# Two residual adapted linear layers, the second with top-two expert gating

A Trainium2 kernel in raw Bass, and a series of changes to it. Each change is traced through the code, then its result is given.

The kernel first loads, transposes and splits both layers' weights into high and low fp32r parts, one load `u` at a time: SP fetches into raw slots of `stage`, `outs` and `x_blocks`, Pool adds the identity diagonal, DVE transposes, ACT writes the high part, and DVE or Pool writes the low part. PE computes layer 0 into `acc0` and layer 1 into `acc1`, each as high and low products plus a low-rank term. Between the layers, a tile goes through the DRAM scratch `x1_scratch` to finish its transposition. After a prologue that overlaps weight preparation with the first tiles, every engine runs a loop over batches with two row tiles per trip. Every hand-over is ordered by explicit counting semaphores such as `w_turned`, `one_added`, `w_hi_done`, `w_lo_by_dve` and `w_lo_by_pool`.

## The inputs

The reference program's inputs, by name, type and shape:

~~~text
x: float32 [8, 256, 1024]
itok_B_0_23: int32 [8]
itok_B_0_7: int32 [8]
L0_cond_W: float32 [1024, 1024]
L0_cond_b: float32 [1024]
L0_cond_lora_As: float32 [32, 1024, 16]
L0_cond_lora_Bs: float32 [32, 16, 1024]
L1_cond_W: float32 [1024, 1024]
L1_cond_Wr: float32 [8, 1024]
L1_cond_A: float32 [8, 16, 1024]
L1_cond_B: float32 [8, 1024, 16]
~~~

## The kernel

This version passes the check below.

~~~python
from contextlib import ExitStack
import concourse.bass as bass
from concourse import mybir
F32 = mybir.dt.float32
F32R = mybir.dt.float32r
I32 = mybir.dt.int32
U32 = mybir.dt.uint32
ALU = mybir.AluOpType
ACT = mybir.ActivationFunctionType
P = 128
BANK = 512
LANG_BIAS = 5.0
SCALING = 32.0 / 16.0
def build(nc, x, adapter_ids, language_ids, w0, bias0, lora_a0, lora_b0, w1, w_router, lora_a1, lora_b1, out):
    BATCH, SEQ, D = x.shape
    SLOTS, _, R0 = lora_a0.shape
    E, R1, _ = lora_a1.shape
    O = w0.shape[0]
    TILES = BATCH * SEQ // P
    KT = D // P
    OT = O // P
    PER_BANK = BANK // P
    ER = E * R1
    AR = ER + E
    PIECES = 3
    PIECE = (O + 2 * R0) // PIECES
    PIECE1 = 4 * (-(-(O + AR) // (4 * PIECES)))
    assert SEQ == 2 * P and O == D and ER == P and KT == 2 * PER_BANK and 4 * R0 == 64 and PIECES * PIECE == O + 2 * R0
    assert D == 4 * KT * 32 and PIECE % 32 == 0 and (PIECES - 1) * PIECE1 < O and PIECE1 <= BANK
    x_rows = x.rearrange("b t d -> (b t) d")
    out_rows = out.rearrange("b t d -> (b t) d")
    a1_rows = lora_a1.rearrange("e r d -> (e r) d")
    x1_scratch = nc.dram_tensor("x1_scratch", (P, D), F32, kind="Internal").ap()
    ctx = ExitStack()
    with ctx:
        def sb(name, shape, dt=F32):
            return ctx.enter_context(nc.sbuf_tensor(name, shape, dt))
        def pb(name, shape):
            return ctx.enter_context(nc.psum_tensor(name, shape, F32))
        def sem(name):
            return ctx.enter_context(nc.semaphore(name))
        w0_hi, w0_lo = sb("w0_hi", [P, KT, O + 2 * R0], F32R), sb("w0_lo", [P, KT, O], F32R)
        a0 = w0_hi[:, :, O:O + 2 * R0]
        w1_hi, w1_lo = sb("w1_hi", [P, KT, O + AR], F32R), sb("w1_lo", [P, KT, O + AR], F32R)
        b1_hi, b1_lo = sb("b1_hi", [P, O], F32R), sb("b1_lo", [P, O], F32R)
        a0_raw = sb("a0_raw", [P, KT, R0])
        b0_raw = sb("b0_raw", [P, O])
        b0 = sb("b0", [P, O], F32R)
        x_blocks, x_turned_blocks = sb("x_blocks", [P, D]), sb("x_turned_blocks", [P, D])
        xT_hi, xT_lo = sb("xT_hi", [P, KT, P], F32R), sb("xT_lo", [P, KT, P], F32R)
        x1_turned_rows, x1_turned_blocks = sb("x1_turned_rows", [P, D]), sb("x1_turned_blocks", [P, D])
        x1T_hi, x1T_lo = sb("x1T_hi", [P, KT, P], F32R), sb("x1T_lo", [P, KT, P], F32R)
        outs = sb("outs", [P, 2, O])
        stage = sb("stage", [P, 2, D])
        h_part = sb("h_part", [P, R0])
        h_nat = sb("h_nat", [P, R0])
        h_stack = sb("h_stack", [P, 4, 32])
        hT = sb("hT", [P, P], F32R)
        h1_nat = sb("h1_nat", [P, ER])
        logits = sb("logits", [P, E])
        top = sb("top", [P, 8])
        top_index = sb("top_index", [P, 8], U32)
        top_index_f = sb("top_index_f", [P, 2])
        top_gap = sb("top_gap", [P, 1])
        top_exp = sb("top_exp", [P, 1])
        exp_sum = sb("exp_sum", [P, 1])
        exp_inv = sb("exp_inv", [P, 1])
        top_gate = sb("top_gate", [P, 2])
        gate_each = sb("gate_each", [P, 2, E])
        gates = sb("gates", [P, E])
        gated = sb("gated", [P, ER])
        gT_hi, gT_lo = sb("gT_hi", [P, P], F32R), sb("gT_lo", [P, P], F32R)
        ident = sb("ident", [P, P])
        one = sb("one", [P, 1])
        experts = sb("experts", [P, E])
        languages = sb("languages", [P, BATCH], I32)
        languages_f = sb("languages_f", [P, BATCH])
        language_bias = sb("language_bias", [P, BATCH, E])
        adapters = sb("adapters", [1, BATCH], I32)
        acc0 = pb("acc0", [P, PIECES, BANK])
        h_sum = acc0[:, PIECES - 1, O - (PIECES - 1) * PIECE:PIECE]
        acc1 = pb("acc1", [P, PIECES, BANK])
        ar_sum = acc1[:, PIECES - 1, O - (PIECES - 1) * PIECE1:O - (PIECES - 1) * PIECE1 + AR]
        h_bank = pb("h_bank", [P, BANK])
        g_bank = pb("g_bank", [P, BANK])
        ids_in = sem("ids_in")
        languages_in = sem("languages_in")
        bias_in = sem("bias_in")
        x_in = sem("x_in")
        x1_stored, x1_in = sem("x1_stored"), sem("x1_in")
        a0_in, b0_in = sem("a0_in"), sem("b0_in")
        pair_in = [sem("pair_in_stage"), sem("pair_in_outs")]
        single_in = [sem(f"single_in{s}") for s in range(3)]
        out_stored = [sem("out_stored_even"), sem("out_stored_odd")]
        ident_made, consts_made, b0_cleared = sem("ident_made"), sem("consts_made"), sem("b0_cleared")
        pool_step = sem("pool_step")
        one_added, w_lo_by_pool = sem("one_added"), sem("w_lo_by_pool")
        a0_split, b0_split, bias_split = sem("a0_split"), sem("b0_split"), sem("bias_split")
        b1_turned = sem("b1_turned")
        x0_used, x1_used = sem("x0_used"), sem("x1_used")
        h_summed, h_turned, y0_summed = sem("h_summed"), sem("h_turned"), sem("y0_summed")
        ar_summed, g_turned, y1_summed = sem("ar_summed"), sem("g_turned"), sem("y1_summed")
        w_hi_done, b1_ordered, b1_hi_done = sem("w_hi_done"), sem("b1_ordered"), sem("b1_hi_done")
        x_hi_done, x1_hi_done = sem("x_hi_done"), sem("x1_hi_done")
        h_part_done, hT_done, b0_hi_done = sem("h_part_done"), sem("hT_done"), sem("b0_hi_done")
        exp_done, g_hi_done, out_done = sem("exp_done"), sem("g_hi_done"), sem("out_done")
        w_turned, x_turned, x1_turned = sem("w_turned"), sem("x_turned"), sem("x1_turned")
        w_lo_by_dve, b1_lo_done = sem("w_lo_by_dve"), sem("b1_lo_done")
        x_lo_done, x1_lo_done = sem("x_lo_done"), sem("x1_lo_done")
        h_stacked, gap_done, gated_done, g_lo_done = sem("h_stacked"), sem("gap_done"), sem("gated_done"), sem("g_lo_done")
        setup_step, h_step, gate_step = sem("setup_step"), sem("h_step"), sem("gate_step")
        loads = ([("w0", t) for t in (6, 7, 5, 4, 3, 2, 1, 0)] + [("a1", 0)] + [("w1", t) for t in range(OT - 2, OT)]
                 + [("router", 0)] + [("w1", t) for t in range(OT - 2)])
        B1_LOAD = len(loads)
        singles = [stage[:, 0, :], stage[:, 1, :], x_blocks[:, :]]
        x1_buffers = [x1_turned_rows[:, :], x1_turned_blocks[:, :]]
        def single_slot(u):
            return u if u < 2 else (u - OT) % 3
        def raw_slot(u):
            if 2 <= u < OT:
                return (stage, outs)[u // 2 % 2][:, 1 - u % 2, :]
            return singles[single_slot(u)]
        def turned_slot(u):
            return x1_buffers[u % 2] if u < OT else outs[:, u % 2, :]
        def wait_raw_free(engine, u):
            if u < OT:
                if u >= 4:
                    engine.wait_ge(w_turned, u - 2)
            elif u == OT + 2:
                engine.wait_ge(x_turned, 2)
            else:
                engine.wait_ge(w_turned, OT - 2 if u < OT + 2 else u - 2)
        def wait_raw(engine, u):
            if u < 2:
                engine.wait_ge(single_in[single_slot(u)], 64)
            elif u < OT:
                engine.wait_ge(pair_in[u // 2 % 2], 64 * (u // 4 + (u // 2 % 2)))
            else:
                before = (u - OT) // 3 + (1 if single_slot(u) < 2 else 0)
                engine.wait_ge(single_in[single_slot(u)], 64 * before + (16 if u == B1_LOAD else 64))
        def wait_turned_free(engine, u):
            if OT <= u < OT + 2:
                engine.wait_ge(w_turned, OT)
            elif u >= 2:
                wait_split(engine, u - 1)
        def gets_one(u):
            return loads[u][0] in ("w0", "w1")
        def additions(u):
            return len([v for v in range(u + 1) if gets_one(v)])
        def loaded_through(names):
            return 1 + max(u for u, load in enumerate(loads) if load in names)
        pool_lows = (3, 6, 9, 12, 14, 16)
        def wait_split(engine, count):
            by_pool = len([u for u in range(count) if u in pool_lows])
            if count > by_pool:
                engine.wait_ge(w_lo_by_dve, count - by_pool)
            if by_pool:
                engine.wait_ge(w_lo_by_pool, by_pool)
        H0_AT, H1_AT, X1L_AT = OT - 3, OT + 2, OT + 5
        LATE = (3, OT + 6)
        assert H0_AT < OT <= H1_AT < X1L_AT < B1_LOAD
        b1_staged, b1_rows = raw_slot(B1_LOAD), turned_slot(B1_LOAD)
        def in_place(blocks, ks=slice(0, KT)):
            return blocks.rearrange("p (b k j) -> p b k j", b=4, k=KT)[:, :, ks, :]
        def chunks(target, ks=slice(0, KT)):
            return target[:, ks, :].rearrange("p k (b j) -> p b k j", b=4)
        def weight_target(u, w):
            kind, t = loads[u]
            turned = turned_slot(u)
            if kind == "router":
                return w[1][:, :, O + ER:O + AR], turned[:, 0:KT * 32].rearrange("p (k j) -> p k j", k=KT)[:, :, 0:E]
            start = {"w0": t * P, "w1": t * P, "a1": O}[kind]
            return chunks(w[kind != "w0"][:, :, start:start + P]), in_place(turned)
        def b1_target(b1, g):
            return b1[:, :].rearrange("q (p j) -> q j p", j=OT)[:, g * PER_BANK:(g + 1) * PER_BANK, :]
        def b1_bank(g):
            return (h_bank, g_bank)[g][:, :].rearrange("p (k n) -> p k n", k=PER_BANK)
        block = ctx.enter_context(nc.Block())
        @block.sync
        def _(sp):
            def load_blocks(dst, src, arrived):
                for a in range(4):
                    sp.dma_start(dst[32 * a:32 * a + 32, :].rearrange("j (b n) -> j b n", b=4),
                                 src[:, D // 4 * a:D // 4 * (a + 1)].rearrange("(b j) n -> j b n", b=4)
                                 ).then_inc(arrived, 16)
            def load_weights(u):
                wait_raw_free(sp, u)
                slot = raw_slot(u)
                arrived = single_in[single_slot(u)]
                if u == B1_LOAD:
                    sp.dma_start(slot.rearrange("p (e n) -> p e n", e=E),
                                 lora_b1.rearrange("e (p j) r -> p e (j r)", p=P)).then_inc(arrived, 16)
                    return
                kind, t = loads[u]
                if kind == "router":
                    for a in range(4):
                        sp.dma_start(slot[32 * a:32 * a + E, 0:D // 4], w_router[:, D // 4 * a:D // 4 * (a + 1)]
                                     ).then_inc(arrived, 16)
                else:
                    rows = {"w0": w0, "w1": w1, "a1": a1_rows}[kind]
                    load_blocks(slot, rows[t * P:(t + 1) * P, :], arrived)
            def load_pair(u):
                wait_raw_free(sp, u)
                t = loads[u + 1][1]
                pair = (stage, outs)[u // 2 % 2]
                for a in range(4):
                    sp.dma_start(pair[32 * a:32 * a + 32, :, :].rearrange("j s (b n) -> j (s b) n", b=4),
                                 w0[t * P:(t + 2) * P, D // 4 * a:D // 4 * (a + 1)].rearrange(
                                     "(b j) n -> j b n", b=8)).then_inc(pair_in[u // 2 % 2], 16)
            def load_x(i):
                load_blocks(x_blocks[:, :], x_rows[bass.ds(i * P, P), :], x_in)
            def store_x1(i):
                sp.wait_ge(x1_turned, 2 * i + 2)
                sp.dma_start(x1_scratch, x1_turned_rows[:, :]).then_inc(x1_stored, 16)
            def place_x1(i):
                sp.wait_ge(x1_stored, 16 * (i + 1))
                load_blocks(x1_turned_blocks[:, :], x1_scratch, x1_in)
            def slot_id(b):
                return sp.value_load(adapters[0:1, bass.ds(b, 1)], min_val=0, max_val=SLOTS - 1)
            def load_a0(s):
                for a in range(4):
                    sp.dma_start(a0_raw[32 * a:32 * a + 32, :, :],
                                 lora_a0[bass.ds(s, 1), D // 4 * a:D // 4 * (a + 1), :].rearrange(
                                     "s (k c) r -> c (s k) r", k=KT)).then_inc(a0_in, 16)
            def load_b0(s):
                for q in range(4):
                    sp.dma_start(b0_raw[q * R0:(q + 1) * R0, :],
                                 lora_b0[bass.ds(s, 1), :, :].rearrange("s r o -> (s r) o")).then_inc(b0_in, 16)
            def store_out(i, slot):
                sp.wait_ge(out_done, 2 * (i + 1))
                sp.dma_start(out_rows[bass.ds(i * P, P), :], outs[:, slot, :]).then_inc(out_stored[slot], 16)
            sp.dma_start(adapters[0:1, :], adapter_ids.rearrange("(a b) -> a b", a=1)).then_inc(ids_in, 16)
            load_x(0)
            for u in range(2):
                load_weights(u)
            sp.wait_ge(ids_in, 16)
            first_id = slot_id(0)
            load_pair(2)
            load_a0(first_id)
            load_pair(4)
            load_pair(6)
            sp.wait_ge(b0_cleared, 1)
            load_b0(first_id)
            for row in (64, 96):
                sp.dma_start(b0_raw[row:row + 1, :], bias0.rearrange("(a b) -> a b", a=1)).then_inc(bias_in, 16)
            sp.dma_start(languages[:, :], language_ids.rearrange("(a b) -> a b", a=1).to_broadcast([P, BATCH])
                         ).then_inc(languages_in, 16)
            sp.wait_ge(x_turned, 1)
            load_x(1)
            for u in range(OT, OT + 4):
                load_weights(u)
            store_x1(0)
            for u in range(OT + 4, OT + 6):
                load_weights(u)
            wait_split(sp, OT)
            place_x1(0)
            for u in range(OT + 6, B1_LOAD + 1):
                load_weights(u)
            sp.wait_ge(w_turned, B1_LOAD)
            for slot in range(2):
                sp.sem_inc(out_stored[slot], 16)
            with sp.Fori(1, TILES // 2) as n:
                s = slot_id(n)
                sp.wait_ge(a0_split, n)
                load_a0(s)
                sp.wait_ge(b0_split, n)
                load_b0(s)
                for slot in range(2):
                    i = 2 * n + slot
                    sp.wait_ge(x_turned, i)
                    load_x(i)
                    store_x1(i - 1)
                    place_x1(i - 1)
                    store_out(i - 2, slot)
            store_x1(TILES - 1)
            place_x1(TILES - 1)
            for slot in range(2):
                store_out(TILES - 2 + slot, slot)
            for slot in range(2):
                sp.wait_ge(out_stored[slot], 16 * (TILES // 2 + 1))
        @block.gpsimd
        def _(pool):
            steps = [0]
            def link(ins):
                steps[0] += 1
                ins.then_inc(pool_step, 1)
                pool.wait_ge(pool_step, steps[0])
            link(nc.gpsimd.memset(ident[:, :], 0.0))
            nc.gpsimd.affine_select(out=ident[:, :], in_=ident[:, :], compare_op=ALU.not_equal, fill=1.0, base=0,
                                    pattern=[[-1, P]], channel_multiplier=1).then_inc(ident_made, 1)
            pool.wait_ge(ident_made, 1)
            nc.gpsimd.memset(b0_raw[:, :], 0.0).then_inc(b0_cleared, 1)
            pool.wait_ge(b0_cleared, 1)
            link(nc.gpsimd.memset(one[:, :], 1.0))
            link(nc.gpsimd.memset(h_stack[:, :, :], 0.0))
            link(nc.gpsimd.memset(h_stack[:, 2:4, 0:1], 1.0))
            nc.gpsimd.iota(experts[:, :], pattern=[[1, E]], base=0, channel_multiplier=0,
                           allow_small_or_imprecise_dtypes=True).then_inc(consts_made, 1)
            pool.wait_ge(consts_made, 1)
            def split_a0(b, done):
                pool.wait_ge(a0_in, 64 * (b + 1))
                nc.gpsimd.tensor_tensor(out=a0[:, :, 0:R0], in0=a0_raw[:, :, :],
                                        in1=one[:, :].rearrange("p (a b) -> p a b", a=1).to_broadcast([P, KT, R0]),
                                        op=ALU.mult).then_inc(pool_step, 1)
                pool.wait_ge(pool_step, done)
                nc.gpsimd.tensor_tensor(out=a0[:, :, R0:2 * R0], in0=a0_raw[:, :, :],
                                        in1=a0[:, :, 0:R0].bitcast(F32), op=ALU.subtract).then_inc(a0_split, 1)
                pool.wait_ge(a0_split, b + 1)
            def high_b0(b, done):
                pool.wait_ge(b0_in, 64 * (b + 1))
                nc.gpsimd.tensor_tensor(out=b0[0:64, :], in0=b0_raw[0:64, :], in1=one[0:64, :].to_broadcast([64, O]),
                                        op=ALU.mult).then_inc(pool_step, 1)
                pool.wait_ge(pool_step, done)
            def low_b0(b):
                nc.gpsimd.tensor_tensor(out=b0[32:64, :], in0=b0_raw[32:64, :],
                                        in1=b0[32:64, :].bitcast(F32), op=ALU.subtract).then_inc(b0_split, 1)
                pool.wait_ge(b0_split, b + 1)
            def x_low(i):
                for bank in range(2):
                    ks = slice(bank * PER_BANK, (bank + 1) * PER_BANK)
                    pool.wait_ge(x_hi_done, 2 * i + bank + 1)
                    nc.gpsimd.tensor_tensor(out=chunks(xT_lo, ks), in0=in_place(x_turned_blocks[:, :], ks),
                                            in1=chunks(xT_hi, ks).bitcast(F32), op=ALU.subtract).then_inc(x_lo_done, 1)
                    pool.wait_ge(x_lo_done, 2 * i + bank + 1)
            def add_one(u):
                t = loads[u][1]
                wait_raw(pool, u)
                group = slice(32 * (t // 2), 32 * (t // 2) + 32)
                first = raw_slot(u)[group, 128 * (t % 2):128 * (t % 2) + 32]
                diagonal = bass.AP(tensor=first.tensor, offset=first.offset,
                                   ap=[list(first.ap[0]), [D // 4 + 32, 4], [1, 32]])
                ones = ident[group, group].rearrange("p (a n) -> p a n", a=1).to_broadcast([32, 4, 32])
                nc.gpsimd.tensor_tensor(out=diagonal, in0=diagonal, in1=ones, op=ALU.add).then_inc(one_added, 1)
                pool.wait_ge(one_added, additions(u))
            def low_weights(u):
                pool.wait_ge(w_hi_done, u + 1)
                lo, src = weight_target(u, (w0_lo, w1_lo))
                hi, _ = weight_target(u, (w0_hi, w1_hi))
                nc.gpsimd.tensor_tensor(out=lo, in0=src, in1=hi.bitcast(F32), op=ALU.subtract).then_inc(w_lo_by_pool, 1)
                pool.wait_ge(w_lo_by_pool, len([v for v in pool_lows if v <= u]))
            add_one(0)
            add_one(1)
            add_one(2)
            add_one(3)
            split_a0(0, steps[0] + 1)
            low_weights(3)
            add_one(4)
            add_one(5)
            add_one(6)
            add_one(7)
            low_weights(6)
            pool.wait_ge(b0_hi_done, 1)
            low_b0(0)
            nc.gpsimd.tensor_tensor(out=b0[96:128, :], in0=b0_raw[96:128, :],
                                    in1=b0[96:128, :].bitcast(F32), op=ALU.subtract).then_inc(bias_split, 1)
            pool.wait_ge(bias_split, 1)
            for u in range(OT, B1_LOAD):
                if gets_one(u):
                    add_one(u)
                if u - 1 in pool_lows:
                    low_weights(u - 1)
            base = steps[0] + 1
            with pool.Fori(1, TILES // 2) as n:
                pool.wait_ge(h_summed, 2 * n)
                split_a0(n, 2 * n + (base - 1))
                x_low(2 * n)
                pool.wait_ge(y0_summed, PIECES * 2 * n)
                high_b0(n, 2 * n + base)
                low_b0(n)
                x_low(2 * n + 1)
        @block.tensor
        def _(pe):
            def turn_b1():
                pe.wait_ge(b1_ordered, 1)
                for g in range(2):
                    for k in range(PER_BANK):
                        j = g * PER_BANK + k
                        last = nc.tensor.transpose(b1_bank(g)[:, k, :], b1_rows[:, j * P:(j + 1) * P], ident[:, :])
                    last.then_inc(b1_turned, 1)
            def base0(i, piece, end_of_tile=1):
                start = piece * PIECE
                low_end = min(start + PIECE, O)
                last_piece = piece == PIECES - 1
                bank = acc0[:, piece, :]
                for k in range(KT):
                    nc.tensor.matmul(bank[:, 0:PIECE], xT_hi[:, k, :], w0_hi[:, k, start:start + PIECE],
                                     start=(k == 0), stop=False)
                    nc.tensor.matmul(bank[:, 0:low_end - start], xT_hi[:, k, :], w0_lo[:, k, start:low_end],
                                     start=False, stop=False)
                    last = nc.tensor.matmul(bank[:, 0:PIECE], xT_lo[:, k, :], w0_hi[:, k, start:start + PIECE],
                                            start=False, stop=last_piece and k == KT - 1)
                if last_piece:
                    last.then_inc(h_summed, 1)
                if piece == end_of_tile:
                    last.then_inc(x0_used, 1)
            def tile_ready(i, b):
                pe.wait_ge(x_lo_done, 2 * i + 2)
                pe.wait_ge(x1_turned, 2 * i)
                pe.wait_ge(a0_split, b + 1)
            def base1(j, piece):
                last_piece = piece == PIECES - 1
                if last_piece:
                    pe.wait_ge(x1_lo_done, 2 * j + 2)
                    if not (isinstance(j, int) and j == 0):
                        pe.wait_ge(out_done, 2 * j)
                start, end = piece * PIECE1, min((piece + 1) * PIECE1, O + AR)
                for k in range(KT):
                    for x_part, w_part in ((x1T_hi, w1_hi), (x1T_hi, w1_lo), (x1T_lo, w1_hi)):
                        final = k == KT - 1 and x_part is x1T_lo
                        last = nc.tensor.matmul(acc1[:, piece, 0:end - start], x_part[:, k, :],
                                                w_part[:, k, start:end], start=(k == 0 and w_part is w1_hi and x_part is x1T_hi),
                                                stop=last_piece and final)
                if last_piece:
                    last.then_inc(ar_summed, 1)
                if piece == 1:
                    last.then_inc(x1_used, 1)
            def turn_h(i):
                pe.wait_ge(h_stacked, i + 1)
                nc.tensor.transpose(h_bank[:, 0:P], h_stack[:, :, :].rearrange("p a b -> p (a b)"),
                                    ident[:, :]).then_inc(h_turned, 1)
            def lora0(i, b):
                pe.wait_ge(hT_done, i + 1)
                pe.wait_ge(b0_split, b + 1)
                pe.wait_ge(bias_split, 1)
                for piece in (PIECES - 1, 0, 1):
                    start, end = piece * PIECE, min((piece + 1) * PIECE, O)
                    nc.tensor.matmul(acc0[:, piece, 0:end - start], hT[:, :], b0[:, start:end], start=False,
                                     stop=True, skip_group_check=(piece == PIECES - 1)).then_inc(y0_summed, 1)
            def turn_g(j):
                pe.wait_ge(gated_done, j + 1)
                nc.tensor.transpose(g_bank[:, 0:P], gated[:, :], ident[:, :]).then_inc(g_turned, 1)
            def lora1(j):
                pe.wait_ge(g_lo_done, j + 1)
                for piece in (PIECES - 1, 0, 1):
                    start, end = piece * PIECE1, min((piece + 1) * PIECE1, O)
                    for g_part, b_part in ((gT_hi, b1_hi), (gT_hi, b1_lo), (gT_lo, b1_hi)):
                        final = g_part is gT_lo
                        last = nc.tensor.matmul(acc1[:, piece, 0:end - start], g_part[:, :], b_part[:, start:end],
                                                start=False, stop=final, skip_group_check=(piece == PIECES - 1))
                    last.then_inc(y1_summed, 1)
            pe.wait_ge(ident_made, 1)
            pe.wait_ge(x_lo_done, 2)
            pe.wait_ge(a0_split, 1)
            for piece in (2, 1, 0):
                tiles = range(piece * PIECE // P, min((piece + 1) * PIECE - 1, O - 1) // P + 1)
                wait_split(pe, loaded_through([("w0", t) for t in tiles]))
                base0(0, piece, end_of_tile=0)
                if piece == 1:
                    turn_h(0)
            lora0(0, 0)
            tile_ready(1, 0)
            base0(1, 2)
            base0(1, 0)
            turn_h(1)
            base0(1, 1)
            lora0(1, 0)
            for piece in (2, 0, 1):
                tiles = range(piece * PIECE1 // P, min((piece + 1) * PIECE1 - 1, O - 1) // P + 1)
                wait_split(pe, loaded_through([("w1", t) for t in tiles] + [("a1", 0), ("router", 0)]))
                base1(0, piece)
                if piece == 0:
                    turn_b1()
            pe.wait_ge(b1_lo_done, 2)
            turn_g(0)
            with pe.Fori(1, TILES // 2) as n:
                for s in range(2):
                    i = 2 * n + s
                    tile_ready(i, n)
                    base0(i, 2)
                    lora1(i - 2)
                    base0(i, 0)
                    turn_h(i)
                    base0(i, 1)
                    lora0(i, n)
                    base1(i - 1, 2)
                    base1(i - 1, 0)
                    base1(i - 1, 1)
                    turn_g(i - 1)
            lora1(TILES - 2)
            base1(TILES - 1, 2)
            base1(TILES - 1, 0)
            base1(TILES - 1, 1)
            turn_g(TILES - 1)
            lora1(TILES - 1)
        @block.scalar
        def _(act):
            def copy(dst, src, scale=1.0):
                return nc.scalar.activation(dst, src, ACT.Copy, scale=scale)
            def high_weights(lo, hi):
                for u in range(lo, hi):
                    act.wait_ge(w_turned, u + 1)
                    dst, src = weight_target(u, (w0_hi, w1_hi))
                    copy(dst, src).then_inc(w_hi_done, 1)
            def b1_highs():
                for g in range(2):
                    act.wait_ge(b1_turned, g + 1)
                    copy(b1_target(b1_hi, g), b1_bank(g)).then_inc(b1_hi_done, 1)
            def x_highs(i):
                act.wait_ge(x_turned, i + 1)
                if not (isinstance(i, int) and i == 0):
                    act.wait_ge(x0_used, i)
                for bank in range(2):
                    ks = slice(bank * PER_BANK, (bank + 1) * PER_BANK)
                    copy(chunks(xT_hi, ks), in_place(x_turned_blocks[:, :], ks)).then_inc(x_hi_done, 1)
            def x1_highs(i):
                act.wait_ge(x1_in, 64 * (i + 1))
                if not (isinstance(i, int) and i == 0):
                    act.wait_ge(x1_used, i)
                for bank in range(2):
                    ks = slice(bank * PER_BANK, (bank + 1) * PER_BANK)
                    copy(chunks(x1T_hi, ks), in_place(x1_turned_blocks[:, :], ks)).then_inc(x1_hi_done, 1)
            def y_out(j, slot, stores_before):
                act.wait_ge(out_stored[slot], 16 * (stores_before + 1))
                cols = slice((PIECES - 1) * PIECE1, O)
                act.wait_ge(y1_summed, 3 * j + 1)
                copy(outs[:, slot, cols], acc1[:, PIECES - 1, 0:O - (PIECES - 1) * PIECE1]).then_inc(out_done, 1)
                cols = slice(0, 2 * PIECE1)
                act.wait_ge(y1_summed, 3 * j + 3)
                copy(outs[:, slot, cols].rearrange("p (c n) -> p c n", c=2), acc1[:, 0:2, 0:PIECE1]
                     ).then_inc(out_done, 1)
            def h_low_part(i):
                act.wait_ge(h_summed, i + 1)
                copy(h_part[:, :], h_sum[:, R0:2 * R0], scale=SCALING).then_inc(h_part_done, 1)
            def exp_gap(j):
                act.wait_ge(gap_done, j + 1)
                nc.scalar.activation(top_exp[:, :], top_gap[:, :], ACT.Exp).then_inc(exp_done, 1)
            def h_out(i):
                act.wait_ge(h_turned, i + 1)
                copy(hT[:, :], h_bank[:, 0:P]).then_inc(hT_done, 1)
            def g_high(j):
                act.wait_ge(g_turned, j + 1)
                copy(gT_hi[:, :], g_bank[:, 0:P]).then_inc(g_hi_done, 1)
            x_highs(0)
            high_weights(0, H0_AT + 1)
            h_low_part(0)
            high_weights(H0_AT + 1, OT)
            act.wait_ge(b0_in, 64)
            act.wait_ge(bias_in, 32)
            copy(b0[:, :], b0_raw[:, :]).then_inc(b0_hi_done, 1)
            h_out(0)
            high_weights(OT, OT + 1)
            x_highs(1)
            high_weights(OT + 1, H1_AT + 1)
            h_low_part(1)
            high_weights(H1_AT + 1, X1L_AT - 1)
            h_out(1)
            high_weights(X1L_AT - 1, X1L_AT + 1)
            x1_highs(0)
            high_weights(X1L_AT + 1, B1_LOAD)
            wait_raw(act, B1_LOAD)
            wait_turned_free(act, B1_LOAD)
            copy(b1_rows.rearrange("p (j e r) -> p e j r", j=OT, e=E),
                 b1_staged.rearrange("p (e j r) -> p e j r", e=E, j=OT)).then_inc(b1_ordered, 1)
            b1_highs()
            with act.Fori(1, TILES // 2) as n:
                for s in range(2):
                    i = 2 * n + s
                    x_highs(i)
                    exp_gap(i - 2)
                    g_high(i - 2)
                    h_low_part(i)
                    x1_highs(i - 1)
                    y_out(i - 2, s, n - 1)
                    h_out(i)
            exp_gap(TILES - 2)
            g_high(TILES - 2)
            x1_highs(TILES - 1)
            y_out(TILES - 2, 0, TILES // 2 - 1)
            exp_gap(TILES - 1)
            g_high(TILES - 1)
            y_out(TILES - 1, 1, TILES // 2 - 1)
        @block.vector
        def _(dve):
            def turn_weights(u):
                if gets_one(u):
                    dve.wait_ge(one_added, additions(u))
                else:
                    wait_raw(dve, u)
                wait_turned_free(dve, u)
                size = KT * 32 if loads[u][0] == "router" else D
                nc.vector.transpose(turned_slot(u)[:, 0:size], raw_slot(u)[:, 0:size]
                                    ).then_inc(w_turned, 1)
            def low_weights(u):
                if u in pool_lows:
                    return
                dve.wait_ge(w_hi_done, u + 1)
                lo, src = weight_target(u, (w0_lo, w1_lo))
                hi, _ = weight_target(u, (w0_hi, w1_hi))
                nc.vector.tensor_tensor(out=lo, in0=src, in1=hi.bitcast(F32), op=ALU.subtract).then_inc(w_lo_by_dve, 1)
            def weights(lo, hi):
                for u in range(lo, hi):
                    if u + 1 < B1_LOAD and u + 1 not in LATE:
                        turn_weights(u + 1)
                    low_weights(u)
            def x_lows(i):
                for bank in range(2):
                    ks = slice(bank * PER_BANK, (bank + 1) * PER_BANK)
                    dve.wait_ge(x_hi_done, 2 * i + bank + 1)
                    nc.vector.tensor_tensor(out=chunks(xT_lo, ks), in0=in_place(x_turned_blocks[:, :], ks),
                                            in1=chunks(xT_hi, ks).bitcast(F32), op=ALU.subtract).then_inc(x_lo_done, 1)
            def b1_lows():
                for g in range(2):
                    dve.wait_ge(b1_hi_done, g + 1)
                    nc.vector.tensor_tensor(out=b1_target(b1_lo, g), in0=b1_bank(g),
                                            in1=b1_target(b1_hi, g).bitcast(F32), op=ALU.subtract
                                            ).then_inc(b1_lo_done, 1)
            def x1_lows(i):
                for bank in range(2):
                    ks = slice(bank * PER_BANK, (bank + 1) * PER_BANK)
                    dve.wait_ge(x1_hi_done, 2 * i + bank + 1)
                    nc.vector.tensor_tensor(out=chunks(x1T_lo, ks), in0=in_place(x1_turned_blocks[:, :], ks),
                                            in1=chunks(x1T_hi, ks).bitcast(F32), op=ALU.subtract
                                            ).then_inc(x1_lo_done, 1)
            def stack_h(i):
                dve.wait_ge(h_part_done, i + 1)
                nc.vector.scalar_tensor_tensor(out=h_nat[:, :], in0=h_sum[:, 0:R0], scalar=SCALING,
                                               in1=h_part[:, :], op0=ALU.mult, op1=ALU.add).then_inc(h_step, 1)
                twice = h_nat[:, :].rearrange("p (a r) -> p a r", a=1).to_broadcast([P, 2, R0])
                dve.wait_ge(h_step, 2 * i + 1)
                nc.vector.tensor_copy(h_stack[:, 0:2, 0:R0].bitcast(F32R), twice).then_inc(h_step, 1)
                dve.wait_ge(h_step, 2 * i + 2)
                nc.vector.tensor_tensor(out=h_stack[:, 0:2, R0:2 * R0], in0=twice, in1=h_stack[:, 0:2, 0:R0],
                                        op=ALU.subtract).then_inc(h_stacked, 1)
            def set_language_bias():
                dve.wait_ge(languages_in, 16)
                dve.wait_ge(consts_made, 1)
                nc.vector.tensor_copy(languages_f[:, :], languages[:, :]).then_inc(setup_step, 1)
                dve.wait_ge(setup_step, 1)
                nc.vector.tensor_tensor(
                    out=language_bias[:, :, :],
                    in0=experts[:, :].rearrange("p (a e) -> p a e", a=1).to_broadcast([P, BATCH, E]),
                    in1=languages_f[:, :].rearrange("p (b a) -> p b a", a=1).to_broadcast([P, BATCH, E]),
                    op=ALU.is_equal).then_inc(setup_step, 1)
                dve.wait_ge(setup_step, 2)
                nc.vector.tensor_scalar(language_bias[:, :, :], language_bias[:, :, :], LANG_BIAS, None,
                                        ALU.mult).then_inc(setup_step, 1)
                dve.wait_ge(setup_step, 3)
            GATE_STEPS = 12
            def gate(j, b):
                step = [0]
                def mark(ins):
                    step[0] += 1
                    ins.then_inc(gate_step, 1)
                def link(ins):
                    mark(ins)
                    dve.wait_ge(gate_step, GATE_STEPS * j + step[0])
                dve.wait_ge(ar_summed, j + 1)
                link(nc.vector.tensor_tensor(out=logits[:, :], in0=ar_sum[:, ER:AR],
                                             in1=language_bias[:, bass.ds(b, 1), :].rearrange("p a e -> p (a e)"),
                                             op=ALU.add))
                mark(nc.vector.tensor_copy(h1_nat[:, :], ar_sum[:, 0:ER]))
                link(nc.vector.max(out=top[:, :], in_=logits[:, :]))
                nc.vector.tensor_tensor(out=top_gap[:, :], in0=top[:, 1:2], in1=top[:, 0:1],
                                        op=ALU.subtract).then_inc(gap_done, 1)
                link(nc.vector.max_index(out=top_index[:, :], in_max=top[:, :], in_values=logits[:, :]))
                mark(nc.vector.tensor_copy(top_index_f[:, :], top_index[:, 0:2]))
                dve.wait_ge(exp_done, j + 1)
                link(nc.vector.tensor_scalar(exp_sum[:, :], top_exp[:, :], 1.0, None, ALU.add))
                link(nc.vector.reciprocal(exp_inv[:, :], exp_sum[:, :]))
                mark(nc.vector.tensor_scalar(top_gate[:, 0:1], exp_inv[:, :], SCALING, None, ALU.mult))
                link(nc.vector.scalar_tensor_tensor(out=top_gate[:, 1:2], in0=top_exp[:, :], scalar=SCALING,
                                                    in1=exp_inv[:, :], op0=ALU.mult, op1=ALU.mult))
                mark(nc.vector.tensor_scalar(gate_each[:, 0, :], experts[:, :], top_index_f[:, 0:1],
                                             top_gate[:, 0:1], ALU.is_equal, ALU.mult))
                link(nc.vector.tensor_scalar(gate_each[:, 1, :], experts[:, :], top_index_f[:, 1:2],
                                             top_gate[:, 1:2], ALU.is_equal, ALU.mult))
                link(nc.vector.tensor_tensor(out=gates[:, :], in0=gate_each[:, 0, :], in1=gate_each[:, 1, :],
                                             op=ALU.add))
                assert step[0] == GATE_STEPS
                nc.vector.tensor_tensor(
                    out=gated[:, :].rearrange("p (e r) -> p e r", e=E),
                    in0=h1_nat[:, :].rearrange("p (e r) -> p e r", e=E),
                    in1=gates[:, :].rearrange("p (e a) -> p e a", a=1).to_broadcast([P, E, R1]),
                    op=ALU.mult).then_inc(gated_done, 1)
            def turn_x(i):
                dve.wait_ge(x_in, 64 * (i + 1))
                if not (isinstance(i, int) and i == 0):
                    dve.wait_ge(x_lo_done, 2 * i)
                nc.vector.transpose(x_turned_blocks[:, :], x_blocks[:, :]).then_inc(x_turned, 1)
            def turn_x1(i):
                if not (isinstance(i, int) and i == 0):
                    dve.wait_ge(x1_stored, 16 * i)
                cols = slice((PIECES - 1) * PIECE, O)
                dve.wait_ge(y0_summed, 3 * i + 1)
                nc.vector.transpose(x1_turned_rows[:, cols], acc0[:, PIECES - 1, 0:O - (PIECES - 1) * PIECE]
                                    ).then_inc(x1_turned, 1)
                cols = slice(0, 2 * PIECE)
                dve.wait_ge(y0_summed, 3 * i + 3)
                nc.vector.transpose(x1_turned_rows[:, cols].rearrange("p (c n) -> p c n", c=2),
                                    acc0[:, 0:2, 0:PIECE]).then_inc(x1_turned, 1)
            def g_low(j):
                dve.wait_ge(g_hi_done, j + 1)
                nc.vector.tensor_tensor(out=gT_lo[:, :], in0=g_bank[:, 0:P], in1=gT_hi[:, :].bitcast(F32),
                                        op=ALU.subtract).then_inc(g_lo_done, 1)
            turn_x(0)
            turn_weights(0)
            x_lows(0)
            weights(0, 3)
            turn_weights(3)
            weights(3, H0_AT + 1)
            dve.wait_ge(consts_made, 1)
            stack_h(0)
            weights(H0_AT + 1, OT)
            turn_x(1)
            weights(OT, OT + 1)
            x_lows(1)
            turn_x1(0)
            weights(OT + 1, H1_AT + 1)
            stack_h(1)
            weights(H1_AT + 1, X1L_AT + 1)
            x1_lows(0)
            turn_weights(X1L_AT + 1)
            weights(X1L_AT + 1, B1_LOAD)
            set_language_bias()
            b1_lows()
            with dve.Fori(1, TILES // 2) as n:
                for s in range(2):
                    i = 2 * n + s
                    turn_x(i)
                    turn_x1(i - 1)
                    gate(i - 2, n - 1)
                    g_low(i - 2)
                    stack_h(i)
                    x1_lows(i - 1)
            turn_x1(TILES - 1)
            gate(TILES - 2, BATCH - 1)
            g_low(TILES - 2)
            x1_lows(TILES - 1)
            gate(TILES - 1, BATCH - 1)
            g_low(TILES - 1)
_INS = ["x", "itok_B_0_23", "itok_B_0_7", "L0_cond_W", "L0_cond_b", "L0_cond_lora_As", "L0_cond_lora_Bs",
        "L1_cond_W", "L1_cond_Wr", "L1_cond_A", "L1_cond_B"]
def kernel(**inputs):
    import numpy as _np
    import concourse.bacc as _bacc
    from concourse import mybir as _mybir
    from concourse.bass_utils import run_bass_kernel_spmd as _run
    nc = _bacc.Bacc("TRN2", target_bir_lowering=False, num_devices=1)
    arrays, args = {}, []
    for name in _INS:
        a = _np.ascontiguousarray(inputs[name])
        arrays[f"in_{name}"] = a
        args.append(nc.dram_tensor(f"in_{name}", a.shape, _mybir.dt.from_np(a.dtype), kind="ExternalInput").ap())
    shape = inputs["x"].shape
    args.append(nc.dram_tensor("out_y", shape, _mybir.dt.float32, kind="ExternalOutput").ap())
    build(nc, *args)
    r = _run(nc, [arrays], core_ids=[0])
    return r.results[0]["out_y"]
~~~

## The check

Each version is built for the chip and then run in the instruction-level simulator with its race detector on. The run must end, and the outputs must be finite and agree with the reference within bounds. A version can fail by a data race (a PSUM bank conflict among them), a semaphore race, a deadlock, NaN or inf, wrong values, a read of memory that it has not written, or a refusal by the build. The simulator fills memory that was never written with NaN and refuses most reads of bytes that still belong to an earlier tile.

## Change 1, to the kernel above

~~~diff
--- before.py
+++ after.py
@@ -256,7 +256,6 @@
             place_x1(0)
             for u in range(OT + 6, B1_LOAD + 1):
                 load_weights(u)
-            sp.wait_ge(w_turned, B1_LOAD)
             for slot in range(2):
                 sp.sem_inc(out_stored[slot], 16)
             with sp.Fori(1, TILES // 2) as n:
@@ -346,6 +345,8 @@
             low_weights(3)
             add_one(4)
             add_one(5)
+            pool.wait_ge(b0_hi_done, 1)
+            low_b0(0)
             add_one(6)
             add_one(7)
             low_weights(6)
~~~

The change drops `sp.wait_ge(w_turned, B1_LOAD)` ahead of the SP loop and adds, between `add_one(5)` and `add_one(6)` on Pool, a wait on `b0_hi_done` and a call of `low_b0(0)`, keeping the later pair. Two things are to be checked: whether `x_blocks` holds no weight tile still unturned when the loop's `load_x` fills it, and whether `b0_hi_done` can reach 1 before `add_one(6)` runs.

In `raw_slot`, loads 10, 13 and 16 use `x_blocks`. With the line gone, SP's last wait on `w_turned` is the one in `load_weights(18)`, which asks for 16 and so covers loads 0 to 15. The loop's `load_x(2)` adds `x_turned` at 2, which DVE raises in `turn_x(1)`, long before `turn_weights(16)`. Load 16 can therefore be overwritten unturned, a fault that lies inside the loop.

On ACT, the copy that raises `b0_hi_done` follows `high_weights(H0_AT + 1, OT)`, which covers loads 6 and 7 and first waits for `w_turned` at 7. The seventh transposition is DVE's `turn_weights(6)`, which waits for `one_added` at `additions(6)`, 7. The seventh addition is `add_one(6)`, now behind `pool.wait_ge(b0_hi_done, 1)`.

Pool stops with `one_added` at 6, DVE with `w_turned` at 6, and ACT with `b0_hi_done` at 0: Pool waits for ACT, ACT for DVE, and DVE for Pool. SP stops at load 10, because `turn_x(1)` stands behind `turn_weights(6)`. Neither the loop nor the kept second `low_b0(0)`, which would subtract an already low part from `b0_raw`, is reached.

Verdict: it deadlocks.

Result: the version deadlocked.

~~~text
DeadlockException: Deadlock detected!
simulate(): machine quiescent with 8 timeline(s) still parked — deadlock:
  Core 0: DVE waits for PL, PL waits for ACT, ACT waits for DVE.
  The program has branches, so an instruction said to be still to come may never run.
  Core 0: DVE is stuck at I-1422 (EventSemaphore, just before kernel.py:582): one_added (Sem119) is 6 and must be >= 7. PL I-388 (TensorTensor, kernel.py:332) would add 1, but comes 2 instructions after I-385, where PL is stuck; 9 more instructions would add to it.
  Core 0: PL is stuck at I-385 (TensorTensor, kernel.py:314): b0_hi_done (Sem140) is 0 and must be >= 1. ACT I-1246 (Activation, kernel.py:489) would add 1, but comes 3 instructions after I-1241, where ACT is stuck.
[cut]
~~~

## Change 2, to the kernel above

~~~diff
--- before.py
+++ after.py
@@ -112,32 +112,27 @@
         loads = ([("w0", t) for t in (6, 7, 5, 4, 3, 2, 1, 0)] + [("a1", 0)] + [("w1", t) for t in range(OT - 2, OT)]
                  + [("router", 0)] + [("w1", t) for t in range(OT - 2)])
         B1_LOAD = len(loads)
-        singles = [stage[:, 0, :], stage[:, 1, :], x_blocks[:, :]]
         x1_buffers = [x1_turned_rows[:, :], x1_turned_blocks[:, :]]
-        def single_slot(u):
-            return u if u < 2 else (u - OT) % 3
         def raw_slot(u):
             if 2 <= u < OT:
                 return (stage, outs)[u // 2 % 2][:, 1 - u % 2, :]
-            return singles[single_slot(u)]
+            return stage[:, u % 2, :]
         def turned_slot(u):
             return x1_buffers[u % 2] if u < OT else outs[:, u % 2, :]
         def wait_raw_free(engine, u):
             if u < OT:
                 if u >= 4:
                     engine.wait_ge(w_turned, u - 2)
-            elif u == OT + 2:
-                engine.wait_ge(x_turned, 2)
             else:
-                engine.wait_ge(w_turned, OT - 2 if u < OT + 2 else u - 2)
+                engine.wait_ge(w_turned, OT - 2 if u < OT + 2 else u - 1)
         def wait_raw(engine, u):
             if u < 2:
-                engine.wait_ge(single_in[single_slot(u)], 64)
+                engine.wait_ge(single_in[u], 64)
             elif u < OT:
                 engine.wait_ge(pair_in[u // 2 % 2], 64 * (u // 4 + (u // 2 % 2)))
             else:
-                before = (u - OT) // 3 + (1 if single_slot(u) < 2 else 0)
-                engine.wait_ge(single_in[single_slot(u)], 64 * before + (16 if u == B1_LOAD else 64))
+                before = 1 + (u - OT) // 2
+                engine.wait_ge(single_in[u % 2], 64 * before + (16 if u == B1_LOAD else 64))
         def wait_turned_free(engine, u):
             if OT <= u < OT + 2:
                 engine.wait_ge(w_turned, OT)
@@ -157,7 +152,7 @@
             if by_pool:
                 engine.wait_ge(w_lo_by_pool, by_pool)
         H0_AT, H1_AT, X1L_AT = OT - 3, OT + 2, OT + 5
-        LATE = (3, OT + 6)
+        LATE = (OT + 6,)
         assert H0_AT < OT <= H1_AT < X1L_AT < B1_LOAD
         b1_staged, b1_rows = raw_slot(B1_LOAD), turned_slot(B1_LOAD)
         def in_place(blocks, ks=slice(0, KT)):
@@ -186,7 +181,7 @@
             def load_weights(u):
                 wait_raw_free(sp, u)
                 slot = raw_slot(u)
-                arrived = single_in[single_slot(u)]
+                arrived = single_in[u % 2]
                 if u == B1_LOAD:
                     sp.dma_start(slot.rearrange("p (e n) -> p e n", e=E),
                                  lora_b1.rearrange("e (p j) r -> p e (j r)", p=P)).then_inc(arrived, 16)
@@ -237,12 +232,12 @@
             first_id = slot_id(0)
             load_pair(2)
             load_a0(first_id)
-            load_pair(4)
-            load_pair(6)
             sp.wait_ge(b0_cleared, 1)
             load_b0(first_id)
             for row in (64, 96):
                 sp.dma_start(b0_raw[row:row + 1, :], bias0.rearrange("(a b) -> a b", a=1)).then_inc(bias_in, 16)
+            load_pair(4)
+            load_pair(6)
             sp.dma_start(languages[:, :], language_ids.rearrange("(a b) -> a b", a=1).to_broadcast([P, BATCH])
                          ).then_inc(languages_in, 16)
             sp.wait_ge(x_turned, 1)
@@ -256,7 +251,6 @@
             place_x1(0)
             for u in range(OT + 6, B1_LOAD + 1):
                 load_weights(u)
-            sp.wait_ge(w_turned, B1_LOAD)
             for slot in range(2):
                 sp.sem_inc(out_stored[slot], 16)
             with sp.Fori(1, TILES // 2) as n:
@@ -346,11 +340,11 @@
             low_weights(3)
             add_one(4)
             add_one(5)
+            pool.wait_ge(b0_hi_done, 1)
+            low_b0(0)
             add_one(6)
             add_one(7)
             low_weights(6)
-            pool.wait_ge(b0_hi_done, 1)
-            low_b0(0)
             nc.gpsimd.tensor_tensor(out=b0[96:128, :], in0=b0_raw[96:128, :],
                                     in1=b0[96:128, :].bitcast(F32), op=ALU.subtract).then_inc(bias_split, 1)
             pool.wait_ge(bias_split, 1)
@@ -359,6 +353,11 @@
                     add_one(u)
                 if u - 1 in pool_lows:
                     low_weights(u - 1)
+            wait_raw(pool, B1_LOAD)
+            wait_turned_free(pool, B1_LOAD)
+            nc.gpsimd.tensor_copy(b1_rows.rearrange("p (j e r) -> p e j r", j=OT, e=E),
+                                  b1_staged.rearrange("p (e j r) -> p e j r", e=E, j=OT)).then_inc(b1_ordered, 1)
+            pool.wait_ge(b1_ordered, 1)
             base = steps[0] + 1
             with pool.Fori(1, TILES // 2) as n:
                 pool.wait_ge(h_summed, 2 * n)
@@ -531,12 +530,13 @@
                 act.wait_ge(g_turned, j + 1)
                 copy(gT_hi[:, :], g_bank[:, 0:P]).then_inc(g_hi_done, 1)
             x_highs(0)
-            high_weights(0, H0_AT + 1)
-            h_low_part(0)
-            high_weights(H0_AT + 1, OT)
+            high_weights(0, 4)
             act.wait_ge(b0_in, 64)
             act.wait_ge(bias_in, 32)
             copy(b0[:, :], b0_raw[:, :]).then_inc(b0_hi_done, 1)
+            high_weights(4, H0_AT + 1)
+            h_low_part(0)
+            high_weights(H0_AT + 1, OT)
             h_out(0)
             high_weights(OT, OT + 1)
             x_highs(1)
@@ -547,10 +547,6 @@
             high_weights(X1L_AT - 1, X1L_AT + 1)
             x1_highs(0)
             high_weights(X1L_AT + 1, B1_LOAD)
-            wait_raw(act, B1_LOAD)
-            wait_turned_free(act, B1_LOAD)
-            copy(b1_rows.rearrange("p (j e r) -> p e j r", j=OT, e=E),
-                 b1_staged.rearrange("p (e j r) -> p e j r", e=E, j=OT)).then_inc(b1_ordered, 1)
             b1_highs()
             with act.Fori(1, TILES // 2) as n:
                 for s in range(2):
@@ -695,9 +691,7 @@
             turn_x(0)
             turn_weights(0)
             x_lows(0)
-            weights(0, 3)
-            turn_weights(3)
-            weights(3, H0_AT + 1)
+            weights(0, H0_AT + 1)
             dve.wait_ge(consts_made, 1)
             stack_h(0)
             weights(H0_AT + 1, OT)
~~~

The change stages single weight loads in the two `stage` slots alone, moves the `b1_rows` reordering to Pool, brings the `b0` split forward and drops SP's last `w_turned` wait. Two things are to be checked: whether `wait_raw_free` and `wait_raw` order every reuse of `stage[:, u % 2, :]`, and whether `b0_hi_done` can reach 1 without `add_one(6)` or anything after it on Pool.

Loads 8 and 9 wait for `w_turned` at 6, which covers load 5 in `stage[:, 0, :]` and load 4 in `stage[:, 1, :]`. From load 10 on, the wait is `u - 1`, which covers load `u - 2`, the slot's last tenant. `wait_raw` asks `single_in[u % 2]` for 128 at loads 8 and 9 and 64 more per reuse, up to 6 * 64 + 16 = 400 at load 18. `x_blocks` now holds only x tiles, so `load_x(2)` needs just its own `x_turned` at 2.

ACT raises `b0_hi_done` after `high_weights(0, 4)`, which needs four transpositions and so `add_one(3)`. `b0_in` and `bias_in` come from transfers issued ahead of `load_pair(4)`, behind only `ids_in` and `b0_cleared`. Before its wait Pool needs `a0_in`, `w_hi_done` at 4, and the pair of loads 4 and 5, which waits for `w_turned` at 2. None of these needs `add_one(6)`.

Pool's reordering waits for `wait_split(17)`, 11 low parts by DVE and 6 by Pool, so `outs[:, 0, :]` is free of load 16. `turn_b1` waits for `b1_ordered`, and PE's earlier `lora0(1, 0)` has waited for `hT_done` at 2, so ACT has already read `h_bank`.

Verdict: it passes the check.

Result: the version passed the check.

## Change 3, on top of change 2

~~~diff
--- before.py
+++ after.py
@@ -90,17 +90,17 @@
         x1_stored, x1_in = sem("x1_stored"), sem("x1_in")
         a0_in, b0_in = sem("a0_in"), sem("b0_in")
         pair_in = [sem("pair_in_stage"), sem("pair_in_outs")]
-        single_in = [sem(f"single_in{s}") for s in range(3)]
+        single_in = [sem("single_in_even"), sem("single_in_odd")]
         out_stored = [sem("out_stored_even"), sem("out_stored_odd")]
         ident_made, consts_made, b0_cleared = sem("ident_made"), sem("consts_made"), sem("b0_cleared")
-        pool_step = sem("pool_step")
+        pool_step, b1_ordered = sem("pool_step"), sem("b1_ordered")
         one_added, w_lo_by_pool = sem("one_added"), sem("w_lo_by_pool")
         a0_split, b0_split, bias_split = sem("a0_split"), sem("b0_split"), sem("bias_split")
         b1_turned = sem("b1_turned")
         x0_used, x1_used = sem("x0_used"), sem("x1_used")
         h_summed, h_turned, y0_summed = sem("h_summed"), sem("h_turned"), sem("y0_summed")
         ar_summed, g_turned, y1_summed = sem("ar_summed"), sem("g_turned"), sem("y1_summed")
-        w_hi_done, b1_ordered, b1_hi_done = sem("w_hi_done"), sem("b1_ordered"), sem("b1_hi_done")
+        w_hi_done, b1_hi_done = sem("w_hi_done"), sem("b1_hi_done")
         x_hi_done, x1_hi_done = sem("x_hi_done"), sem("x1_hi_done")
         h_part_done, hT_done, b0_hi_done = sem("h_part_done"), sem("hT_done"), sem("b0_hi_done")
         exp_done, g_hi_done, out_done = sem("exp_done"), sem("g_hi_done"), sem("out_done")
@@ -109,14 +109,12 @@
         x_lo_done, x1_lo_done = sem("x_lo_done"), sem("x1_lo_done")
         h_stacked, gap_done, gated_done, g_lo_done = sem("h_stacked"), sem("gap_done"), sem("gated_done"), sem("g_lo_done")
         setup_step, h_step, gate_step = sem("setup_step"), sem("h_step"), sem("gate_step")
-        loads = ([("w0", t) for t in (6, 7, 5, 4, 3, 2, 1, 0)] + [("a1", 0)] + [("w1", t) for t in range(OT - 2, OT)]
+        loads = ([("w0", t) for t in (6, 7, 4, 5, 2, 3, 0, 1)] + [("a1", 0)] + [("w1", t) for t in range(OT - 2, OT)]
                  + [("router", 0)] + [("w1", t) for t in range(OT - 2)])
         B1_LOAD = len(loads)
         x1_buffers = [x1_turned_rows[:, :], x1_turned_blocks[:, :]]
         def raw_slot(u):
-            if 2 <= u < OT:
-                return (stage, outs)[u // 2 % 2][:, 1 - u % 2, :]
-            return stage[:, u % 2, :]
+            return (stage if u >= OT or u // 2 % 2 == 0 else outs)[:, u % 2, :]
         def turned_slot(u):
             return x1_buffers[u % 2] if u < OT else outs[:, u % 2, :]
         def wait_raw_free(engine, u):
@@ -135,7 +133,7 @@
                 engine.wait_ge(single_in[u % 2], 64 * before + (16 if u == B1_LOAD else 64))
         def wait_turned_free(engine, u):
             if OT <= u < OT + 2:
-                engine.wait_ge(w_turned, OT)
+                engine.wait_ge(w_turned, u - 1)
             elif u >= 2:
                 wait_split(engine, u - 1)
         def gets_one(u):
@@ -144,7 +142,7 @@
             return len([v for v in range(u + 1) if gets_one(v)])
         def loaded_through(names):
             return 1 + max(u for u, load in enumerate(loads) if load in names)
-        pool_lows = (3, 6, 9, 12, 14, 16)
+        pool_lows = (6, 9, 12, 14, 16)
         def wait_split(engine, count):
             by_pool = len([u for u in range(count) if u in pool_lows])
             if count > by_pool:
@@ -196,7 +194,7 @@
                     load_blocks(slot, rows[t * P:(t + 1) * P, :], arrived)
             def load_pair(u):
                 wait_raw_free(sp, u)
-                t = loads[u + 1][1]
+                t = loads[u][1]
                 pair = (stage, outs)[u // 2 % 2]
                 for a in range(4):
                     sp.dma_start(pair[32 * a:32 * a + 32, :, :].rearrange("j s (b n) -> j (s b) n", b=4),
@@ -230,8 +228,8 @@
                 load_weights(u)
             sp.wait_ge(ids_in, 16)
             first_id = slot_id(0)
+            load_a0(first_id)
             load_pair(2)
-            load_a0(first_id)
             sp.wait_ge(b0_cleared, 1)
             load_b0(first_id)
             for row in (64, 96):
@@ -334,10 +332,9 @@
                 pool.wait_ge(w_lo_by_pool, len([v for v in pool_lows if v <= u]))
             add_one(0)
             add_one(1)
+            split_a0(0, steps[0] + 1)
             add_one(2)
             add_one(3)
-            split_a0(0, steps[0] + 1)
-            low_weights(3)
             add_one(4)
             add_one(5)
             pool.wait_ge(b0_hi_done, 1)
~~~

The change lists each `w0` pair in ascending order, makes `raw_slot` use `u % 2` throughout, gives the low part of load 3 to DVE, and issues the first `a0` load and split earlier. Two things are to be checked: whether `w_turned` at `u - 1` frees the `outs` slot that `turned_slot(u)` overwrites, and whether `load_pair` puts each tile where `raw_slot` and `weight_target` expect it.

`turned_slot(8)` is `outs[:, 0, :]`, and with `u % 2` that slot's raw tenant is load 6. The wait is `w_turned` at 7, which covers transpositions 0 to 6. `turned_slot(9)` is `outs[:, 1, :]`, the raw slot of load 7, and its wait is 8. Each threshold covers exactly the tile it overwrites.

`loads` now begins 6, 7, 4, 5, 2, 3, 0, 1, so `loads[u][1]` gives 4, 2 and 0 for pairs 2, 4 and 6. `load_pair` puts tile `t` in slot 0 and `t + 1` in slot 1. `raw_slot(u)` reads slot 0 for even and slot 1 for odd loads, and `weight_target` takes its columns from the same `loads[u]`.

Without 3 in `pool_lows`, DVE's `low_weights(3)` runs between `turn_weights(4)` and `turn_weights(5)`. The latter's `wait_split(4)` asks `w_lo_by_dve` for 4, and four low parts precede it. `load_a0` follows only `ids_in`, so `a0_in` reaches 64 and the earlier `split_a0` lets Pool go on to `add_one(2)`.

Verdict: it passes the check.

Result: the version passed the check.

## Change 4, on top of change 3

~~~diff
--- before.py
+++ after.py
@@ -194,7 +194,7 @@
                     load_blocks(slot, rows[t * P:(t + 1) * P, :], arrived)
             def load_pair(u):
                 wait_raw_free(sp, u)
-                t = loads[u][1]
+                t = loads[u + 1][1]
                 pair = (stage, outs)[u // 2 % 2]
                 for a in range(4):
                     sp.dma_start(pair[32 * a:32 * a + 32, :, :].rearrange("j s (b n) -> j (s b) n", b=4),
@@ -228,8 +228,10 @@
                 load_weights(u)
             sp.wait_ge(ids_in, 16)
             first_id = slot_id(0)
+            load_pair(2)
             load_a0(first_id)
-            load_pair(2)
+            load_pair(4)
+            load_pair(6)
             sp.wait_ge(b0_cleared, 1)
             load_b0(first_id)
             for row in (64, 96):
~~~

The change makes `load_pair` take its first tile from `loads[u + 1]`, puts `load_pair(2)` ahead of `load_a0`, and adds calls of `load_pair(4)` and `load_pair(6)` before the wait on `b0_cleared`. Two things are to be checked: whether `t` is the lower tile of the pair that `loads` lists, and whether no transfer into a pair's slots is outstanding once `add_one` works on them.

`loads` begins with tiles 6, 7, 4, 5, 2, 3, 0, 1, so `loads[u + 1][1]` is 5, 3 and 1 for pairs 2, 4 and 6. `raw_slot(2)` is slot 0, where `weight_target` expects tile 4, but `load_pair(2)` puts tile 5 there. The pairs are shifted by one tile. That gives wrong values, which the check compares only once the run has ended.

The version it starts from already calls `load_pair(4)` and `load_pair(6)` after the bias loads, so each now runs twice. Both calls of `load_pair(4)` fill both slots of `stage` and wait only for `w_turned` at 2. Between them SP waits for 4, in the first `load_pair(6)`, so the last transposition SP knows of is that of load 3.

The first call's arrival lets Pool run `add_one(4)` and DVE run `turn_weights(4)`, which reads `stage[:, 0, :]` and raises `w_turned` to 5. SP waits for neither before the second call writes those bytes. The transpose of load 4 and that write are unordered, a race met while the kernel still runs.

Verdict: it fails with a data race.

Result: the version failed with a data race.

~~~text
RaceCondition: Single-core race (core 0)
WRITE(stage) without proper synchronization with prior op READ(stage) which is DVE instruction #11, but this WRITE is only synchronized with DVE instructions through #9. The current op is SDMA packets on HWDGE queue of SP (qSPDynamicHW) engines 0,1,2,3,4,5,6,7,8,9,10,11,12,13,14,15 (#35 on engine 0).
Prior Instruction I-1417 : DVE StreamTranspose wait:S[w_lo_by_dve]>=3 out=[dt.float32@x1_turned_rows_set:[[1024, 128], [1, 1024]]] in=[dt.float32@stage_set:[[2048, 128], [1, 1024]]]  update:S[w_turned]++1
[cut]
~~~

## Change 5, to the kernel above

~~~diff
--- before.py
+++ after.py
@@ -340,17 +340,16 @@
                 pool.wait_ge(w_lo_by_pool, len([v for v in pool_lows if v <= u]))
             add_one(0)
             add_one(1)
+            split_a0(0, steps[0] + 1)
             add_one(2)
             add_one(3)
-            split_a0(0, steps[0] + 1)
-            low_weights(3)
             add_one(4)
             add_one(5)
+            pool.wait_ge(b0_hi_done, 1)
+            low_b0(0)
             add_one(6)
             add_one(7)
             low_weights(6)
-            pool.wait_ge(b0_hi_done, 1)
-            low_b0(0)
             nc.gpsimd.tensor_tensor(out=b0[96:128, :], in0=b0_raw[96:128, :],
                                     in1=b0[96:128, :].bitcast(F32), op=ALU.subtract).then_inc(bias_split, 1)
             pool.wait_ge(bias_split, 1)
~~~

The change moves `split_a0(0, ...)` ahead of `add_one(2)`, takes the `low_weights(3)` call out of Pool's stream, and moves the `b0_hi_done` wait with `low_b0(0)` ahead of `add_one(6)`. Two things are to be checked: whether every load listed in `pool_lows` still gets its low part and its `w_lo_by_pool` increment, and whether `b0_hi_done` can reach 1 before `add_one(6)` runs.

`pool_lows` still lists 3, so DVE's `low_weights(3)` returns at once, and Pool's call is gone. The later Pool loop reaches only loads 9, 12, 14 and 16. Load 3 gets no low part, and the first `w_lo_by_pool` increment is that of `low_weights(6)`. On DVE, `turn_weights(5)` calls `wait_split(4)`, which counts load 3 as Pool's and asks for `w_lo_by_pool` at 1.

On ACT, the copy that raises `b0_hi_done` follows `high_weights(0, H0_AT + 1)`, loads 0 to 5. Its last step waits for `w_turned` at 6, which `turn_weights(5)` would raise. Pool waits for `b0_hi_done` ahead of `add_one(6)`, `add_one(7)` and `low_weights(6)`.

So DVE waits for Pool's `low_weights(6)`, Pool for ACT's copy, and ACT for DVE's sixth transposition, with `w_turned` at 5. A second circle lies behind: the copy also follows `high_weights(H0_AT + 1, OT)`, which needs `w_turned` at 7 and so `add_one(6)`. DVE stops one transposition before that one matters.

Verdict: it deadlocks.

Result: the version deadlocked.

~~~text
DeadlockException: Deadlock detected!
simulate(): machine quiescent with 12 timeline(s) still parked — deadlock:
  Core 0: PL waits for ACT, ACT waits for DVE, DVE waits for PL.
  The program has branches, so an instruction said to be still to come may never run.
  Core 0: PL is stuck at I-383 (TensorTensor, kernel.py:315): b0_hi_done (Sem140) is 0 and must be >= 1. ACT I-1241 (Activation, kernel.py:487) would add 1, but comes 5 instructions after I-1232, where ACT is stuck.
  Core 0: ACT is stuck at I-1232 (Activation, kernel.py:487): w_turned (Sem144) is 5 and must be >= 6. DVE I-1412 (StreamTranspose, kernel.py:580) would add 1, but DVE is stuck at it; 12 more instructions would add to it.
[cut]
~~~

## Change 6, to the kernel above

~~~diff
--- before.py
+++ after.py
@@ -243,6 +243,8 @@
             load_b0(first_id)
             for row in (64, 96):
                 sp.dma_start(b0_raw[row:row + 1, :], bias0.rearrange("(a b) -> a b", a=1)).then_inc(bias_in, 16)
+            load_pair(4)
+            load_pair(6)
             sp.dma_start(languages[:, :], language_ids.rearrange("(a b) -> a b", a=1).to_broadcast([P, BATCH])
                          ).then_inc(languages_in, 16)
             sp.wait_ge(x_turned, 1)
@@ -256,7 +258,6 @@
             place_x1(0)
             for u in range(OT + 6, B1_LOAD + 1):
                 load_weights(u)
-            sp.wait_ge(w_turned, B1_LOAD)
             for slot in range(2):
                 sp.sem_inc(out_stored[slot], 16)
             with sp.Fori(1, TILES // 2) as n:
~~~

The change adds calls of `load_pair(4)` and `load_pair(6)` after the bias loads, keeping the earlier ones, and drops `sp.wait_ge(w_turned, B1_LOAD)` ahead of the SP loop. Two things are to be checked: whether no transfer into a pair's slots is outstanding while `add_one` and `turn_weights` work on them, and whether `x_blocks` holds no unturned weight tile when the loop's `load_x` fills it.

Both calls of `load_pair(4)` fetch tiles 2 and 3 into both slots of `stage`, and both wait only for `w_turned` at 2. Between them SP passes `load_pair(6)`, at `w_turned` 4, then `b0_cleared`, `load_b0` and the bias loads. None of these says that the first pair transfer has landed: `pair_in[0]` is awaited only in Pool's `add_one(4)` and `add_one(5)`, and SP takes nothing from those before the second call.

The page "DMA: Bandwidth & Descriptors" of the Trainium skill says that sharing an engine or queue does not order two DMAs' writes; only the completion semaphore does. So the second write to `stage` is unordered against the first. The bytes match, but the second can also land after `add_one(4)` and wipe out the added diagonal.

Loads 10, 13 and 16 use `x_blocks`. Without the dropped line, SP's last `w_turned` wait is 16, in `load_weights(18)`, which leaves load 16 out, and `load_x(2)` asks only for `x_turned` at 2. That is a second race, but it lies in the loop, behind the write to `stage` in SP's stream.

Verdict: it fails with a data race.

Result: the version failed with a data race.

~~~text
RaceCondition: Single-core race (core 0)
WRITE(stage) without proper synchronization with prior op WRITE(stage) that updates pair_in_stage to 16, but this WRITE only waited on pair_in_stage >= 0. Both are SDMA packets (numbered per (queue, engine) ring, over the whole run, in the order their producers registered them): prior is packets on HWDGE queue of SP (qSPDynamicHW) engines 0,1,2,3,4,5,6,7,8,9,10,11,12,13,14,15 (#21 on engine 0); current is packets on HWDGE queue of SP (qSPDynamicHW) engines 0,1,2,3,4,5,6,7,8,9,10,11,12,13,14,15 (#35 on engine 0): same ring (engine 0), but no packet from #21 up to (not including) #35 carries DMB [cut]
[cut]
~~~

## Change 7, on top of change 2

~~~diff
--- before.py
+++ after.py
@@ -90,17 +90,17 @@
         x1_stored, x1_in = sem("x1_stored"), sem("x1_in")
         a0_in, b0_in = sem("a0_in"), sem("b0_in")
         pair_in = [sem("pair_in_stage"), sem("pair_in_outs")]
-        single_in = [sem(f"single_in{s}") for s in range(3)]
+        single_in = [sem("single_in_even"), sem("single_in_odd")]
         out_stored = [sem("out_stored_even"), sem("out_stored_odd")]
         ident_made, consts_made, b0_cleared = sem("ident_made"), sem("consts_made"), sem("b0_cleared")
-        pool_step = sem("pool_step")
+        pool_step, b1_ordered = sem("pool_step"), sem("b1_ordered")
         one_added, w_lo_by_pool = sem("one_added"), sem("w_lo_by_pool")
         a0_split, b0_split, bias_split = sem("a0_split"), sem("b0_split"), sem("bias_split")
         b1_turned = sem("b1_turned")
         x0_used, x1_used = sem("x0_used"), sem("x1_used")
         h_summed, h_turned, y0_summed = sem("h_summed"), sem("h_turned"), sem("y0_summed")
         ar_summed, g_turned, y1_summed = sem("ar_summed"), sem("g_turned"), sem("y1_summed")
-        w_hi_done, b1_ordered, b1_hi_done = sem("w_hi_done"), sem("b1_ordered"), sem("b1_hi_done")
+        w_hi_done, b1_hi_done = sem("w_hi_done"), sem("b1_hi_done")
         x_hi_done, x1_hi_done = sem("x_hi_done"), sem("x1_hi_done")
         h_part_done, hT_done, b0_hi_done = sem("h_part_done"), sem("hT_done"), sem("b0_hi_done")
         exp_done, g_hi_done, out_done = sem("exp_done"), sem("g_hi_done"), sem("out_done")
@@ -135,7 +135,7 @@
                 engine.wait_ge(single_in[u % 2], 64 * before + (16 if u == B1_LOAD else 64))
         def wait_turned_free(engine, u):
             if OT <= u < OT + 2:
-                engine.wait_ge(w_turned, OT)
+                engine.wait_ge(w_turned, u - 1)
             elif u >= 2:
                 wait_split(engine, u - 1)
         def gets_one(u):
~~~

The change declares two `single_in` semaphores instead of three, moves the declaration of `b1_ordered`, and changes the `w_turned` threshold in `wait_turned_free` for loads `OT` and `OT + 1` from `OT` to `u - 1`, which lowers it for load `OT` alone. Two things are to be checked: whether the raw tile in the `outs` slot is turned before `turned_slot(u)` overwrites it, and whether every `single_in` index used has a semaphore.

In the version it starts from, `raw_slot(u)` for loads 2 to 7 picks slot `1 - u % 2`, so load 6 sits in `outs[:, 1, :]` and load 7 in `outs[:, 0, :]`. `turned_slot(8)` is `outs[:, 0, :]`. With `u - 1`, `turn_weights(8)` waits for `w_turned` at 7, which covers transpositions 0 to 6. Load 7's is the eighth. For load 9 the threshold 8 covers both tiles.

Load 8 is `a1`, so its other wait is `wait_raw`, on a transfer that SP issued at `w_turned` 6. DVE has only issue order between the two transposes, since `low_weights(6)` returns at once there. The page "VectorE: DVE Perf Modes" of the Trainium skill says that an instruction which is not held can start before earlier ones have finished, and both transposes start in quadrant 0.

`single_in` is indexed by `u` below 2 and by `u % 2` elsewhere, so two semaphores suffice, and `b1_ordered` is still declared once. What remains is the write of `outs[:, 0, :]` by `turn_weights(8)`, unordered against the read by `turn_weights(7)`.

Verdict: it fails with a data race.

Result: the version failed with a data race.

~~~text
RaceCondition: Single-core race (core 0)
WRITE(outs) without proper synchronization with prior op READ(outs) which is DVE instruction #19, but this WRITE is only synchronized with DVE instructions through #17.
Prior Instruction I-1434 : DVE StreamTranspose wait:S[w_lo_by_pool]>=1 out=[dt.float32@x1_turned_blocks_set:[[1024, 128], [1, 1024]]] in=[dt.float32@outs_set:[[2048, 128], [1, 1024]]]  update:S[w_turned]++1
Current Instruction I-1437 : DVE StreamTranspose wait:S[w_turned]>=7 out=[dt.float32@outs_set:[[2048, 128], [1, 1024]]] in=[dt.float32@stage_set:[[2048, 128], [1, 1024]]]  update:S[w_turned]++1
~~~
